# A change to a kernel

A Trainium2 kernel in Tile for eight cores. Each change is traced through the code before it is run; then its result is given, and at the end why.

## The inputs

From the reference program:

~~~python
kernel_name = 'mk_seq_preln_d1_jaxref_r8_23317b'
~~~

The reference program's inputs, by name, type and shape, before any split over the cores:

~~~text
L0_attn_hidden_states: bfloat16 [8, 256, 256]
L0_attn_Wq: bfloat16 [256, 256]
L0_attn_Wk: bfloat16 [256, 256]
L0_attn_Wv: bfloat16 [256, 256]
L0_attn_Wo: bfloat16 [256, 256]
L0_ffn_router_gate: bfloat16 [8, 256]
L0_ffn_expert_gate_up: bfloat16 [8, 256, 256]
L0_ffn_expert_down: bfloat16 [8, 128, 256]
~~~

## The kernel

This version passes the check below. Lines that stand in the diff are not repeated here, as marked.

~~~python
import numpy as np
import ml_dtypes
from concourse import mybir, bass
from concourse.libnrt import PhysicalAddress, get_dma_mask_from_physical, logical_to_physical_core_id
F32 = mybir.dt.float32
BF = mybir.dt.bfloat16
HF = mybir.dt.float16
I32 = mybir.dt.int32
A = mybir.AluOpType
AF = mybir.ActivationFunctionType
# ... lines 11 to 50 stand in the diff
    q = np.arange(256)
    out = np.zeros((128, 4 + 256), np.float32)
    out[:, 0] = 0.25 * (par == 0)
    out[:, 1] = 0.25 * (par == 1)
    out[:, 2] = -1.0 * (par == 0)
    out[:, 3] = -1.0 * (par == 1)
    out[:, 4:] = (1.0 / (q // 32 + 1 + 1e-6))[None, :]
    return out
def kernel(tc, ins, outs):
    nc = tc.nc
    V, S, T, G = nc.vector, nc.scalar, nc.tensor, nc.gpsimd
    ET = mybir.EngineType
    x_d = ins["L0_attn_hidden_states"]
    out = outs[0]
    cb_d = nc.inline_tensor(_consts(), name="cb_tab")
    cs_d = nc.inline_tensor(_safe_consts(), name="cs_tab")
    cf_d = nc.inline_tensor(_fconsts(), name="cf_tab")
    NCB = cb_d.shape[1]
    with (
        tc.sbuf_pool(name="sb", bufs=1) as sb,
        tc.psum_pool(name="ps", bufs=1) as ps,
        tc.manual_schedule(engines={ET.PE, ET.Activation, ET.DVE, ET.Pool}),
    ):
        def sct(shape=(128, 512), dt=F32, n="sc"):
            return ps.tile(list(shape), dt, name=n, tag="sc", bufs=8)
        def sbt(name, shape, dt=F32):
            return sb.tile([128] + list(shape), dt, name=name)
        S.preload_act_table_set("natural_log_exp_and_others")
        x = sbt("x", [2, 256], BF)
        cb = sbt("cb", [NCB], BF)
        cf = sbt("cf", [260])
        W = {n: sbt(n, [2, 256], BF) for n in ("Wq", "Wk", "Wv", "Wo")}
        def ldw(e, n):
            e.dma_start(out=W[n][:], in_=ins["L0_attn_" + n].rearrange("(c p) d -> p c d", p=128))
        nc.sync.dma_start(out=x[:], in_=x_d[0].rearrange("(t p) d -> p t d", p=128))
        nc.scalar.dma_start(out=cb[:, 0:256], in_=cb_d[:, 0:256])
        ldw(nc.sync, "Wk")
        ldw(nc.scalar, "Wq")
        ldw(nc.sync, "Wv")
        nc.sync.dma_start(out=cf[:], in_=cf_d[:, :])
        nc.sync.dma_start(out=cb[:, 256:], in_=cb_d[:, 256:])
        ldw(nc.sync, "Wo")
        wr = sb.tile([8, 256], BF, name="wr")
        nc.sync.dma_start(out=wr[:], in_=ins["L0_ffn_router_gate"][:, :])
        gu = sbt("gu", [8, 2, 256], BF)
        gud = ins["L0_ffn_expert_gate_up"].rearrange("e (c p) f -> p e c f", p=128)
        dn = sbt("dn", [8, 256], BF)
        for i in range(2):
# ... lines 99 to 110 stand in the diff
        V.memset(one[:], 1.0)
        def fill(n, tile):
            for _ in range(n):
                T.matmul(tile[:], z[:, 0:128], z[:], start=True, stop=True)
        pz = sct((128, 4, 128), n="x11")
        fill(7, pz)
        shift = sbt("shift", [1])
        G.memset(shift[:], SHIFT)
        mhalf = sbt("mhalf", [1])
# ... lines 120 to 127 stand in the diff
            p = wp[n] = sct((128, 2, 256), BF)
# ... lines 129 to 134 stand in the diff
            if split:
                o_ = WT[n][:].rearrange("p t c (g e) -> p (c g) t e", g=4)
                i_ = p[:].rearrange("p c (g t e) -> p (c g) t e", g=4, t=2)
# ... lines 138 to 160 stand in the diff
        kb = sbt("kb", [2, 2, 2, 128], HF)
        krm = sbt("krm", [2, 2, 8])
        kr = sbt("kr", [2, 8])
        v = [sbt(f"v{t}", [16, 16], HF) for t in range(2)]
        def norm1(t):
# ... lines 166 to 181 stand in the diff
                for c in range(2):
                    T.matmul(p[:, m, :], WT[n][:, m, c, :], src[:, c, :], start=c == 0, stop=c == 1)
            return p
        def values(t):
            p = sct((128, 256))
            for c in range(2):
                T.matmul(p[:], xTp[t][:, c, :], WT["Wv"][:, c].rearrange("p o e -> p (o e)"), start=c == 0, stop=c == 1)
# ... lines 189 to 196 stand in the diff
            )
        def kbound(t, eng):
            eng.tensor_copy(
                kb[:, t].rearrange("p r m (j k) -> p (r m j) k", j=4),
                krm[:, t].rearrange("p r m -> p (r m)")[:, :, None].broadcast_to([128, 16, 32]),
            )
        def qmask(t, r, pq):
# ... lines 204 to 216 stand in the diff
        def rows(g):
            return slice(32 * g, 32 * g + 32)
        def masked(qt, kt, g):
            return (qt, kt) == (0, 0) or (qt, kt) == (1, 1) and g > 1
        def mask_mm():
            p = sct((128, 4, 128))
            T.matmul(p[:], I, MASK[:, None, :].broadcast_to([128, 4, 128]), start=True, stop=False)
            return p
        def scores(qt, kt, gs):
            ss = {g: P.get(("s", qt, kt, g)) or (mask_mm() if masked(qt, kt, g) else sct((128, 4, 128))) for g in gs}
            for i in range(4):
                for g in gs:
                    T.matmul(ss[g][:, i, :], kT[rows(g), kt, i // 2, :], qm[rows(g), qt, i % 2, i // 2, :], start=not masked(qt, kt, g) and i == 0, stop=False)
            for i in range(4):
                for g in gs:
                    T.matmul(ss[g][:, i, :], kb[rows(g), kt, i % 2, i // 2, :], aq[rows(g), qt, i // 2, :], start=False, stop=i == 3)
            return ss
        def exps(qt, kt, g, s_):
            if masked(qt, kt, g):
                S.activation(E[4 * (qt + kt) + g][:], s_[:], AF.Exp)
            else:
                S.activation(E[4 * (qt + kt) + g][:], s_[:], AF.Exp, bias=shift[:])
# ... lines 239 to 274 stand in the diff
        ys = [sbt(f"y{t}", [256], BF) for t in range(2)]
        xT2 = [sbt(f"xT2{t}", [2, 128], HF) for t in range(2)]
        B = [sbt(f"B{t}", [8, 128], HF) for t in range(2)]
        h2 = [sbt(f"h2{t}", [8, 128], HF) for t in range(2)]
        rt = [(sbt(f"mxr{t}", [8]), sbt(f"nm{t}", [1]), sbt(f"th{t}", [8]), sbt(f"mk{t}", [8]), sbt(f"scr{t}", [8], HF)) for t in range(2)]
        ln2 = [bn(f"f{t}", [0]) for t in range(2)]
        hh = [[(sbt(f"sg{t}{q}", [4, 128], HF), sbt(f"h1{t}{q}", [4, 128], HF)) for q in range(2)] for t in range(2)]
# ... lines 282 to 289 stand in the diff
            st, mv, r = ln2[t]
            V.bn_aggr(mv[:, 0], st[:, 0])
        def add_eps(t):
            st, mv, r = ln2[t]
            V.tensor_scalar(r[:], mv[:, :, 1], 1e-5, None, A.add)
        def neg_mean(t):
            V.tensor_scalar(mh[t][:], ln2[t][1][:, 0, 0:1], -1.0, None, A.mult)
        def rstd(t):
            r = ln2[t][2]
            G.tensor_tensor(r[:], r[:], mhalf[:], A.pow)
        def diag(t):
            V.tensor_scalar(dg[t][:], I, ln2[t][2][:, 0:1], None, A.mult)
        def xpose2(t, p=None):
            p = sct((128, 2, 128))[:] if p is None else p
            for c in range(2):
                T.matmul(p[:, c, :], x1h[t][:, c * 128 : c * 128 + 128], dg[t][:], start=True, stop=False)
                T.matmul(p[:, c, :], mh[t][:, 0:1].broadcast_to([128, 128]), dg[t][:], start=False, stop=True)
            return p
        def logits(t, pl=None):
            pl = sct((128, 8))[:] if pl is None else pl
            for c in range(2):
                T.matmul(pl, xT2[t][:, c, :], WT["r"][:, c, :], start=c == 0, stop=c == 1)
            return pl
        def top2(t, pl):
            mx, nm, th, mk, sc = rt[t]
            V.max(mx[:], pl)
        def middle(t):
            mx, nm, th, mk, sc = rt[t]
            V.tensor_scalar(nm[:], mx[:, 0:1], mx[:, 1:2], -0.5, A.add, A.mult)
        def tanh(t, pl):
            mx, nm, th, mk, sc = rt[t]
            S.activation(th[:], pl, AF.Tanh, bias=nm[:])
        def keep(t, pl):
            mx, nm, th, mk, sc = rt[t]
            V.tensor_scalar(mk[:], pl, mx[:, 1:2], None, A.is_ge)
        def share(t):
            mx, nm, th, mk, sc = rt[t]
            V.scalar_tensor_tensor(sc[:], th[:], 1.0, mk[:], A.add, A.mult)
        def weights(t, q, pb=None):
            pb = sct((128, 4, 128)) if pb is None else pb
            for e in range(4):
                T.matmul(pb[:, e, :], rt[t][4][:, 4 * q + e : 4 * q + e + 1].broadcast_to([128, 128]), HALF, start=True, stop=True)
            return pb
        def wevac(t, q, pb):
            S.copy(B[t][:, 4 * q : 4 * q + 4], pb[:])
        def gate_up(t, q, s_, p=None):
            p = sct((128, 4, 128)) if p is None else p
            for i in range(4):
                for c in range(2):
                    T.matmul(p[:, i, :], gu[:, 4 * q + i, c, s_::2], xT2[t][:, c, :], start=c == 0, stop=c == 1)
            return p
        def silu(t, q, p):
            S.activation(hh[t][q][0][:], p[:], AF.Silu)
        def glu(t, q, p):
            sg, h1 = hh[t][q]
            V.tensor_tensor(h1[:], p[:], sg[:], A.mult)
        def prescale(t, q):
            sg = hh[t][q][0]
            G.tensor_tensor(sg[:], sg[:], B[t][:, 4 * q : 4 * q + 4], A.mult)
        def glu_scaled(t, q, p):
            V.tensor_tensor(h2[t][:, 4 * q : 4 * q + 4], p[:], hh[t][q][0][:], A.mult)
        def scale(t, q):
            V.tensor_tensor(h2[t][:, 4 * q : 4 * q + 4], hh[t][q][1][:], B[t][:, 4 * q : 4 * q + 4], A.mult)
# ... lines 353 to 376 stand in the diff
                G.tensor_copy(
                    qbd[rows(g), :, 2 * g : 2 * g + 2, :].rearrange("p t r q -> p r t q"), qm[rows(g), qt]
                )
            for kt in range(qt + 1):
                diag = kt == qt
                for g in range(4):
                    for r in range(2):
                        G.tensor_scalar(kbd[rows(g), :, 2 * g + r, :], kT[rows(g), kt], cf[rows(g), r : r + 1], None, A.mult)
                V.tensor_tensor(kv[:], qm[:, qt, 0], qm[:, qt, 1], A.add)
                V.tensor_scalar(kv[:], kv[:], 4.0, None, A.mult)
                for t in range(2):
                    for half in range(2):
                        T.matmul(p[:], kv[:, t, :], kbd[:, t, 4 * half : 4 * half + 4, :], start=True, stop=True)
                        mo = mx[:].rearrange("p (a t r) j -> p t a r j", t=2, r=2)[:, t, 2 * half : 2 * half + 2]
                        for a_ in range(2):
                            pa = p[:, 2 * a_ : 2 * a_ + 2, :]
                            if diag:
                                V.tensor_tensor(sm[:, 0:2], pa, MASKD[:, None, :].broadcast_to([128, 2, 128]), A.add)
                                pa = sm[:, 0:2]
                            V.tensor_reduce(mo[:, a_], pa.rearrange("p h (j k) -> p h j k", j=4), X, A.max)
                T.matmul(p[0:64, 0, :], mx[:].rearrange("p h j -> p (h j)"), I, start=True, stop=True)
                V.tensor_copy(mT[0:64], p[0:64, 0, :])
                V.tensor_tensor(
                    mbd[0:64], mT[0:64][:, None, :].broadcast_to([64, 16, 128]), delta[:, :, None].broadcast_to([64, 16, 128]), A.mult
                )
                for t in range(2):
                    for half in range(2):
                        T.matmul(p[:], kT[:, kt, t, :], qbd[:, t, 4 * half : 4 * half + 4, :], start=True, stop=False)
                        mb = mbd[0:64].rearrange("p (a t r) q -> p t a r q", t=2, r=2)[:, t, 2 * half : 2 * half + 2]
                        T.matmul(p[:], ind[0:64], mb, start=False, stop=True)
                        src = p[:]
                        if diag:
                            V.tensor_tensor(sm[:, 0:4], p[:], MASKT[:, None, :].broadcast_to([128, 4, 128]), A.add)
# ... lines 410 to 437 stand in the diff
        big = sbt("big", [128], BF)
# ... lines 439 to 445 stand in the diff
            T.matmul(pf[:], cnt[:, qt : qt + 1], one[:, 0:1], start=True, stop=True)
            V.tensor_copy(fi[qt][:], pf[:])
        def is_bad(qt):
            return nc.values_load(fi[qt][0:1, 0:1], min_val=0, max_val=128, skip_runtime_bounds_check_because="a count of at most 128 ones")
        cctx = tc.collective(replica_groups=[list(range(8))], shared_outs=[every[0][:], every[1][:]], sems=2)
        cc = cctx.__enter__()
        def to_rank0(arm, r):
            first = arm.logical - arm.logical % 8
            src, dst = (logical_to_physical_core_id(first + i, arm.node_id_4) for i in (r, 0))
            return PhysicalAddress.from_phys(dst, node_id=arm.node_id_4), get_dma_mask_from_physical(src, dst)
        def send(t):
            for arm in tc.SwitchCoreId([ET.Pool]):
                r = arm.logical % 8
                pa, mask = to_rank0(arm, r)
                cc.remote_dma(
                    every[t][:, r], ys[t][:], remote_sem=cc.sems[t], pid=pa.pnc, routing_id=pa.rid, dma_engine_mask=mask
                )
        def store(t):
            for arm in tc.SwitchCoreId([ET.Pool, ET.SP]):
                if arm.logical % 8 == 0:
                    cc.wait_inc(cc.sems[t], sum(to_rank0(arm, r)[1].bit_count() for r in range(8)), acquire=[every[t][:]])
                    nc.sync.dma_start(out=out[:, t * 128 : t * 128 + 128, :].rearrange("r p f -> p r f"), in_=every[t][:])
# ... lines 468 to 493 stand in the diff
            "IF0": branch0,
        }
        def group(key, f):
            for g, s_ in f.items():
                P["s", key // 10, key % 10, g] = s_
        ops["s10"] = lambda: group(10, scores(1, 0, (0, 1, 2, 3)))
        ops["s10a"] = lambda: group(10, scores(1, 0, (0, 1)))
        ops["s10b"] = lambda: group(10, scores(1, 0, (2, 3)))
        ops["s11a"] = lambda: group(11, scores(1, 1, (0, 1)))
        ops["s11b"] = lambda: group(11, scores(1, 1, (2, 3)))
        for qt, kt in ((0, 0), (1, 0), (1, 1)):
# ... lines 505 to 518 stand in the diff
            ops["na" + n] = lambda t=t: V.bn_aggr(ln1[1][:, t], ln1[0][:, t])
            ops["ln" + n] = lambda t=t: S.activation(ln1[2][:, t : t + 1], ln1[1][:, t, 1:2], AF.Ln, bias=eps[:])
# ... lines 521 to 545 stand in the diff
            ops["mh" + n] = lambda t=t: neg_mean(t)
# ... lines 547 to 560 stand in the diff
                m = f"{t}{q}"
                for kt in range(t + 1):
                    ops[f"mm{m}{kt}"] = lambda a=(t, q, kt): merge_part(*a)
                ops["gg" + m] = lambda a=(t, q): put(("g", *a), gate_up(*a, 0))
                ops["gu" + m] = lambda a=(t, q): put(("u", *a), gate_up(*a, 1))
                ops["sg" + m] = lambda a=(t, q): silu(*a, P[("g", *a)])
                ops["w" + m] = lambda a=(t, q): put(("w", *a), weights(*a))
                ops["b" + m] = lambda a=(t, q): wevac(*a, P[("w", *a)])
                ops["ps" + m] = lambda a=(t, q): prescale(*a)
                ops["gs" + m] = lambda a=(t, q): glu_scaled(*a, P[("u", *a)])
                ops["gl" + m] = lambda a=(t, q): glu(*a, P[("u", *a)])
# ... lines 572 to 593 stand in the diff
            top2(1, pl)
            middle(1)
            tanh(1, pl)
            keep(1, pl)
            share(1)
            for q in range(2):
                wevac(1, q, weights(1, q, tc_))
                silu(1, q, gate_up(1, q, 0, ta))
# ... lines 602 to 608 stand in the diff
~~~

## The check

Each version is built for the chip and then run in the instruction-level simulator with its race detector on. The run must end, and the outputs must be finite and agree with the reference within bounds. A version can fail by a data race, a semaphore race, a deadlock, NaN or inf, wrong values, a read of memory that it has not written, or a refusal by the build. The simulator fills memory that was never written with NaN and refuses most reads of bytes that still belong to an earlier tile. Tile gives a tile its slot at its first write; tiles of one tag take their slots in the order in which the code first writes them, while other ready work may be reordered; a deadlock over slots is found when the kernel is built.

## Change 1, to the kernel above

~~~diff
--- before.py
+++ after.py
@@ -11,40 +11,36 @@
 X = mybir.AxisListType.X
 SHIFT = 78.0
 TINY = 1e-37
-LIMIT = 1e33
+LIMIT = 1e30
 def input_shard_spec():
     return {"L0_attn_hidden_states": (("core_a", "core_b", "hbm"), None, None)}
 def _consts():
     p = np.arange(128)
     ident = np.eye(128, dtype=np.float32)
-    blk = (p[:, None] // 32) == (p[None, :] // 32)
-    cent = ident - blk.astype(np.float32) / 32.0
     mask = np.where(p[:, None] > p[None, :], -1e30, SHIFT).astype(np.float32)
     oh = np.zeros((128, 128), np.float32)
     oh[p // 32, p] = 1.0
-    up = np.zeros((128, 4, 4, 17), np.float32)
-    low = np.zeros((128, 4, 4, 17), np.float32)
+    up = np.zeros((128, 16, 4), np.float32)
+    low = np.zeros((128, 16, 4), np.float32)
     for i in range(4):
-        low[i, :, :, 16] = TINY
+        low[i] = TINY
         for j in range(4):
-            up[i, :, j, 16] = 1.0 if j > i else TINY
-    half = 0.5 * ident
-    cols = [ident, cent, mask, oh, up.reshape(128, 272), low.reshape(128, 272), half]
+            up[i, :, j] = 1.0 if j > i else TINY
+    kb = np.zeros((128, 4), np.float32)
+    kb[p, p // 32] = 1.0
+    cols = [ident, 0.5 * ident, mask, oh, up.reshape(128, 64), low.reshape(128, 64), kb]
     return np.concatenate(cols, axis=1).astype(ml_dtypes.bfloat16)
 def _safe_consts():
     p = np.arange(128)
     blk = (p[:, None] // 32) == (p[None, :] // 32)
     maskd = np.where(blk & (p[None, :] > p[:, None]), -1e30, 0.0)
     mask = np.where(p[:, None] > p[None, :], -1e30, 0.0)
-    up = np.zeros((128, 8, 4))
-    for j in range(4):
-        up[:, :, j] = (j > p // 32)[:, None]
     ind = np.zeros((128, 128))
     delta = np.zeros((128, 16))
     for r in range(64):
         ind[r, 32 * (r % 4) : 32 * (r % 4) + 32] = -1.0
         delta[r, r // 4] = 1.0
-    return np.concatenate([maskd, mask, up.reshape(128, 32), ind, delta], axis=1).astype(np.float32)
+    return np.concatenate([maskd, mask, ind, delta], axis=1).astype(np.float32)
 def _fconsts():
     p = np.arange(128)
     par = (p // 16) % 2
@@ -99,12 +95,12 @@
             nc.sync.dma_start(out=gu[:, 4 * i : 4 * i + 4], in_=gud[:, 4 * i : 4 * i + 4])
         nc.sync.dma_start(out=dn[:], in_=ins["L0_ffn_expert_down"].rearrange("e p f -> p e f"))
         I = cb[:, 0:128]
-        IC = cb[:, 0:256]
+        HALF = cb[:, 128:256]
         MASK = cb[:, 256:384]
         OH = cb[:, 384:512]
-        UP = cb[:, 512:784].rearrange("p (h c) -> p h c", h=4)
-        LOW = cb[:, 784:1056].rearrange("p (h c) -> p h c", h=4)
-        HALF = cb[:, 1056:1184]
+        UP = cb[:, 512:576]
+        LOW = cb[:, 576:640]
+        KB = cb[:, 640:644]
         z = sbt("z", [512], BF)
         V.memset(z[:], 0.0)
         one = sbt("one", [128], BF)
@@ -120,8 +116,9 @@
         G.memset(mhalf[:], -0.5)
         eps = sbt("eps", [1])
         G.memset(eps[:], 1e-5)
-        vbd = sbt("vbd", [2, 16, 4, 17], HF)
+        vbd = sbt("vbd", [2, 16, 4, 16], HF)
         G.memset(vbd[:, 0], 0.0)
+        G.memset(vbd[:, 1], 0.0)
         WT = {}
         wp = {}
         def weight_mm(n):
@@ -129,6 +126,8 @@
             for c in range(2):
                 for o in range(2):
                     T.transpose(p[:, c, o * 128 : o * 128 + 128], W[n][:, o, c * 128 : c * 128 + 128], I)
+        def copy(e, o_, i_):
+            S.copy(o_, i_) if e == "A" else V.tensor_copy(o_, i_)
         def weight_ev(n, split, eng):
             p = wp[n]
             WT[n] = sbt(n + "T", [2, 2, 128], BF)
@@ -138,23 +137,14 @@
             else:
                 o_ = WT[n][:].rearrange("p c o e -> p c (o e)")
                 i_ = p[:]
-            if eng is S:
-                S.copy(o_, i_)
-            else:
-                V.tensor_copy(o_, i_)
+            copy(eng, o_, i_)
         def bn(n, srcs):
             k = len(srcs)
             st, mv, r = sbt("st" + n, [k, 6]), sbt("mv" + n, [k, 2]), sbt("rs" + n, [k])
             return st, mv, r
         ln1 = bn("a", [0, 1])
-        for j in range(4):
-            G.memset(vbd[32 * j : 32 * j + 32, 0, :, j, 16:17], 1.0)
-        G.memset(vbd[:, 1], 0.0)
-        for j in range(4):
-            G.memset(vbd[32 * j : 32 * j + 32, 1, :, j, 16:17], 1.0)
         xn1 = [sbt(f"xna{t}", [256], HF) for t in range(2)]
         xTp = [sbt(f"xTp{t}", [2, 128], HF) for t in range(2)]
-        xTc = [sbt(f"xTc{t}", [2, 128], HF) for t in range(2)]
         qm = sbt("qm", [2, 2, 2, 128], HF)
         aq = sbt("aq", [2, 2, 128], HF)
         kT = sbt("kT", [2, 2, 128], HF)
@@ -166,16 +156,10 @@
             st, mv, r = ln1
             V.tensor_scalar(xn1[t][:], x[:, t, :], mv[:, t, 0:1], r[:, t : t + 1], A.subtract, A.mult)
         def xpose(t):
-            ps_ = [sct((128, 2, 128)) for _ in range(2)]
-            for s_ in range(2):
-                for c in range(2):
-                    T.matmul(
-                        ps_[s_][:, c, :], xn1[t][:, c * 128 : c * 128 + 128], cb[:, 128 - 128 * s_ : 256 - 128 * s_], start=True, stop=True
-                    )
-            return ps_
-        def xevac(t, ps_):
-            V.tensor_copy(xTc[t][:], ps_[0][:])
-            S.copy(xTp[t][:], ps_[1][:])
+            p = sct((128, 2, 128))
+            for c in range(2):
+                T.matmul(p[:, c, :], xn1[t][:, c * 128 : c * 128 + 128], I, start=True, stop=True)
+            return p
         def proj(n, src):
             p = sct((128, 2, 128))
             for m in range(2):
@@ -189,8 +173,8 @@
             return p
         def kmax(t, pk):
             V.tensor_reduce(kr[:, t], pk[:].rearrange("p m (j k) -> p (m j) k", j=4), X, A.max, apply_absolute_value=True)
-        def kcopy(t, pk):
-            V.tensor_copy(kT[:, t], pk[:])
+        def kcopy(e, t, pk):
+            copy(e, kT[:, t], pk[:])
         def kmask(t):
             V.tensor_tensor(
                 krm[:, t], kr[:, t][:, None, :].broadcast_to([128, 2, 8]), cf[:, 2:4, None].broadcast_to([128, 2, 8]), A.mult
@@ -204,13 +188,13 @@
             S.activation(qm[:, t, r], pq[:], AF.Copy, scale=cf[:, r : r + 1])
         def qabs(t, pq):
             S.activation(aq[:, t], pq[:], AF.Abs, scale=0.25)
-        def vcopy(t, pv):
-            V.tensor_copy(v[t][:], pv[:].rearrange("p (h d) -> p h d", d=16))
+        def vcopy(e, t, pv):
+            copy(e, v[t][:], pv[:].rearrange("p (h d) -> p h d", d=16))
         def vblocks(t):
             for j in range(4):
-                G.tensor_copy(vbd[32 * j : 32 * j + 32, t, :, j, 0:16], v[t][32 * j : 32 * j + 32])
+                G.tensor_copy(vbd[32 * j : 32 * j + 32, t, :, j, :], v[t][32 * j : 32 * j + 32])
         O = [sbt(f"O{t}", [2, 4, 256], HF) for t in range(2)]
-        R = sbt("R", [3, 2, 8, 4])
+        R = sbt("R", [3, 2, 32])
         merged = [sbt(f"m{t}", [2, 128], HF) for t in range(2)]
         E = [sbt(f"e{i}", [4, 128], BF) for i in range(12)]
         x1 = [None, None]
@@ -239,36 +223,34 @@
         def causal(g):
             e = E[8 + g]
             G.affine_select(out=e[:], in_=e[:], pattern=[[0, 4], [1, 128]], compare_op=A.is_ge, fill=0.0, base=0, channel_multiplier=-1)
-        def sums(qt, kt, g):
-            o = sct((128, 4, 128))
-            T.matmul(o[:, :, 0:68], OH, UP if kt == qt else LOW, start=True, stop=False)
+        def totals(qt, kt, s_):
+            T.matmul(s_[:], OH, UP if kt == qt else LOW, start=True, stop=True)
+        def sums(qt, kt, g, o, s_):
+            gp, b = g // 2, g % 2
             for i in range(4):
-                T.matmul(
-                    o[:, i, 0:68], E[4 * (qt + kt) + g][:, i, :],
-                    vbd[:, kt, 4 * g + i].rearrange("p j e -> p (j e)"), start=False, stop=i == 3,
-                )
-            return o
-        def blocks(o):
-            return o[:, :, 0:68].rearrange("p h (j e) -> p h j e", e=17)
-        def recip(qt, kt, g, o):
-            V.reciprocal(R[:, qt + kt, g // 2, 4 * (g % 2) : 4 * (g % 2) + 4], blocks(o)[:, :, :, 16])
-        def divide(qt, kt, g, o):
+                e, h = E[4 * (qt + kt) + g][:, i, :], 4 * b + i
+                T.matmul(o[:, h], e, vbd[:, kt, 8 * gp + h].rearrange("p j e -> p (j e)"), start=True, stop=True)
+                T.matmul(s_[:, gp, 4 * h : 4 * h + 4], e, KB, start=False, stop=True, skip_group_check=True)
+        def recip(qt, kt, gp, s_):
+            V.reciprocal(R[:, qt + kt, gp], s_[:, gp])
+        def divide(qt, kt, gp, o):
             V.tensor_tensor(
-                O[qt][:, kt].rearrange("p j (g h d) -> p g h j d", g=4, h=4)[:, g],
-                blocks(o)[:, :, :, 0:16],
-                R[:, qt + kt, g // 2, 4 * (g % 2) : 4 * (g % 2) + 4, :, None].broadcast_to([128, 4, 4, 16]), A.mult,
+                O[qt][:, kt].rearrange("p j (g h d) -> p g h j d", g=2, h=8)[:, gp],
+                o[:].rearrange("p h (j d) -> p h j d", j=4),
+                R[:, qt + kt, gp].rearrange("p (h j) -> p h j", j=4)[:, :, :, None].broadcast_to([128, 8, 4, 16]), A.mult,
             )
-        def merge_mm(qt, pm, gp, kt):
+        def merge_mm(qt, pm, gp, kt, first):
             for j in range(4):
                 T.matmul(
                     pm[:, gp, :], O[qt][:, kt, j, gp * 128 : gp * 128 + 128], I,
-                    start=(kt, j) == (0, 0), stop=(kt, j) == (qt, 3),
+                    start=first and j == 0, stop=True, skip_group_check=True,
                 )
         def merge(qt, pm):
             rn = cf[:, 4 + 128 * qt : 4 + 128 * qt + 128]
             V.tensor_tensor(merged[qt][:], pm, rn[:, None, :].broadcast_to([128, 2, 128]), A.mult)
+        def residual(qt):
+            T.matmul(x1[qt], I, x[:, qt, :], start=True, stop=False)
         def project(qt):
-            T.matmul(x1[qt], I, x[:, qt, :], start=True, stop=False)
             for gp in range(2):
                 T.matmul(x1[qt], merged[qt][:, gp, :], WT["Wo"][:, gp].rearrange("p o e -> p (o e)"), start=False, stop=gp == 1)
         every = [sbt(f"every{t}", [8, 256], BF) for t in range(2)]
@@ -282,8 +264,8 @@
         x1h = [sbt(f"x1h{t}", [256], HF) for t in range(2)]
         dg = [sbt(f"dg{t}", [128], HF) for t in range(2)]
         mh = [sbt(f"mh{t}", [1], HF) for t in range(2)]
-        def half(t):
-            S.copy(x1h[t][:], x1[t])
+        def half(e, t):
+            copy(e, x1h[t][:], x1[t])
         def stats(t):
             V.bn_stats(ln2[t][0][:, 0], x1[t])
         def aggr(t):
@@ -353,24 +335,22 @@
         def down(t, q):
             for e in range(4 * q, 4 * q + 4):
                 T.matmul(x1[t], h2[t][:, e, :], dn[:, e, :], start=False, stop=e == 7, skip_group_check=True)
-        cs = sbt("cs", [432])
+        cs = sbt("cs", [400])
         MASKD, MASKT = cs[:, 0:128], cs[:, 128:256]
-        UPT = cs[:, 256:288].rearrange("p (h j) -> p h j", j=4)
         ind = sbt("ind", [128], BF)
-        delta = cs[0:64, 416:432]
+        delta = cs[0:64, 384:400]
         sm = sbt("sm", [8, 128])
         mbd = sbt("mbd", [16, 128], BF)
         mx = sbt("mx", [16, 4], BF)
         mT = sbt("mT", [128], BF)
-        sS = sbt("sS", [8, 4])
         qbd = sbt("qbd", [2, 8, 128], HF)
         kbd = sbt("kbd", [2, 8, 128], HF)
         osum = sbt("osum", [256])
         on = sbt("on", [256], HF)
         kv = sbt("kv", [2, 128], HF)
-        def attention_true_max(qt, p, o):
+        def attention_true_max(qt, p, o, so):
             nc.sync.dma_start(out=cs[:], in_=cs_d[:, :])
-            V.tensor_copy(ind[:], cs[:, 288:416])
+            V.tensor_copy(ind[:], cs[:, 256:384])
             G.memset(qbd[:], 0.0)
             G.memset(kbd[:], 0.0)
             for g in range(4):
@@ -410,28 +390,19 @@
                             src = sm[:, 0:4]
                         for a_ in range(2):
                             S.activation(E[4 * (qt + kt) + 2 * half + a_][:, 2 * t : 2 * t + 2], src[:, 2 * a_ : 2 * a_ + 2], AF.Exp)
+                totals(qt, kt, so)
                 for gp in range(2):
                     for b in range(2):
-                        for i in range(4):
-                            T.matmul(
-                                o[b][:, i, 0:68], E[4 * (qt + kt) + 2 * gp + b][:, i, :],
-                                vbd[:, kt, 8 * gp + 4 * b + i].rearrange("p j e -> p (j e)"), start=True, stop=True,
-                            )
-                        so = blocks(o[b])[:, :, :, 16]
-                        sb_ = sS[:, 4 * b : 4 * b + 4]
-                        if diag:
-                            V.tensor_tensor(sb_, so, UPT[:, 0:4], A.add)
-                        else:
-                            V.tensor_copy(sb_, so)
-                        V.reciprocal(R[:, qt + kt, gp, 4 * b : 4 * b + 4], sb_)
-                    for b in range(2):
-                        divide(qt, kt, 2 * gp + b, o[b])
+                        sums(qt, kt, 2 * gp + b, o, so)
+                    recip(qt, kt, gp, so)
+                    divide(qt, kt, gp, o)
             V.tensor_reduce(osum[:], O[qt][:, 0 : qt + 1].rearrange("p k j f -> p f k j"), mybir.AxisListType.XY, A.add)
             V.tensor_copy(on[:], osum[:])
             pm = p[:, 0:2, :]
             for gp in range(2):
                 T.matmul(pm[:, gp, :], on[:, gp * 128 : gp * 128 + 128], I, start=True, stop=True)
             merge(qt, pm)
+            residual(qt)
             project(qt)
         fi = [sb.tile([1, 1], I32, name=f"fi{t}") for t in range(2)]
         cnt = sbt("cnt", [2], BF)
@@ -439,7 +410,7 @@
         def check(qt):
             n = 64 * (qt + 1)
             V.tensor_scalar(
-                big[:, 0:n], R[:, qt : 2 * qt + 1].rearrange("p a b c d -> p (a b c d)"), LIMIT, None, A.is_ge, A.max, accum_out=cnt[:, qt : qt + 1]
+                big[:, 0:n], R[:, qt : 2 * qt + 1].rearrange("p a b c -> p (a b c)"), LIMIT, None, A.is_ge, A.max, accum_out=cnt[:, qt : qt + 1]
             )
         def check2(qt):
             pf = sct((1, 1))
@@ -468,26 +439,34 @@
         P = {}
         def put(k, v_):
             P[k] = v_
-        def pr(t):
+        def rx(t):
             x1[t] = sct((128, 256), n="x10")[:] if t == 0 else pz[:, 0:2, :].rearrange("p a b -> p (a b)")
-            project(t)
+            residual(t)
         def wr_mm():
             p = P["wr"] = sct((128, 2, 8), BF)
             for c in range(2):
                 T.transpose(p[:, c, :], wr[:, c * 128 : c * 128 + 128], I[0:8, 0:8])
         WT["r"] = sbt("WrT", [2, 8], BF)
         def merge_part(t, gp, kt):
-            if (gp, kt) == (0, 0):
+            first = ("m", t) not in P
+            if first:
                 P["m", t] = sct((128, 2, 128))
-            merge_mm(t, P["m", t], gp, kt)
+            merge_mm(t, P["m", t], gp, kt, first)
+        def sums_of(qt, kt, g):
+            n = (qt, kt, g // 2)
+            if ("t", qt, kt) not in P:
+                P["t", qt, kt] = sct((128, 2, 32))
+                totals(qt, kt, P["t", qt, kt])
+            if ("o", *n) not in P:
+                P[("o", *n)] = sct((128, 8, 64))
+            sums(qt, kt, g, P[("o", *n)], P["t", qt, kt])
         def branch0():
             bad = is_bad(0)
             with tc.If(bad > 0, preferred_fallthrough_block=False):
-                fo = [sct((128, 4, 128)) for _ in range(2)]
-                attention_true_max(0, pz, fo)
+                attention_true_max(0, pz, sct((128, 8, 64)), pz[:, 0, 0:64].rearrange("p (a b) -> p a b", a=2))
         ops = {
             "wr_mm": wr_mm,
-            "wre": lambda: V.tensor_copy(WT["r"][:], P["wr"][:]),
+            "wre": lambda e: copy(e, WT["r"][:], P["wr"][:]),
             "pre": lambda: P.update({("s", 0, 0, g): mask_mm() for g in range(4)}),
             "s00": lambda: scores(0, 0, (0, 1, 2, 3)),
             "tl": lambda: S.preload_act_table_set("silu_and_others"),
@@ -505,14 +484,16 @@
             for g in range(4):
                 n = f"{qt}{kt}{g}"
                 ops["e" + n] = lambda a=(qt, kt, g): exps(*a, P[("s", *a)])
-                ops["su" + n] = lambda a=(qt, kt, g): put(("o", *a), sums(*a))
-                ops["rc" + n] = lambda a=(qt, kt, g): recip(*a, P[("o", *a)])
-                ops["dv" + n] = lambda a=(qt, kt, g): divide(*a, P[("o", *a)])
+                ops["su" + n] = lambda a=(qt, kt, g): sums_of(*a)
+            for gp in range(2):
+                n = f"{qt}{kt}{gp}"
+                ops["rc" + n] = lambda a=(qt, kt, gp): recip(*a, P["t", a[0], a[1]])
+                ops["dv" + n] = lambda a=(qt, kt, gp): divide(*a, P[("o", *a)])
         for g in range(4):
             ops[f"af{g}"] = lambda g=g: causal(g)
-        for w, e in ("kD", "qA", "vA", "oD"):
+        for w in "kqvo":
             ops[f"W{w}m"] = lambda w=w: weight_mm("W" + w)
-            ops[f"W{w}e"] = lambda w=w, e=e: weight_ev("W" + w, w in "kq", S if e == "A" else V)
+            ops[f"W{w}e"] = lambda e, w=w: weight_ev("W" + w, w in "kq", e)
         for t in range(2):
             n = str(t)
             ops["nb" + n] = lambda t=t: V.bn_stats(ln1[0][:, t], x[:, t, :])
@@ -521,25 +502,25 @@
             ops["le" + n] = lambda t=t: S.activation(ln1[2][:, t : t + 1], ln1[2][:, t : t + 1], AF.Exp, scale=-0.5)
             ops["xn" + n] = lambda t=t: norm1(t)
             ops["xp" + n] = lambda t=t: put(("x", t), xpose(t))
-            ops["xTc" + n] = lambda t=t: V.tensor_copy(xTc[t][:], P["x", t][0][:])
-            ops["xTp" + n] = lambda t=t: S.copy(xTp[t][:], P["x", t][1][:])
+            ops["xTp" + n] = lambda e, t=t: copy(e, xTp[t][:], P["x", t][:])
             ops["pq" + n] = lambda t=t: put(("q", t), proj("Wq", xTp[t]))
-            ops["pk" + n] = lambda t=t: put(("k", t), proj("Wk", xTc[t]))
+            ops["pk" + n] = lambda t=t: put(("k", t), proj("Wk", xTp[t]))
             ops["pv" + n] = lambda t=t: put(("v", t), values(t))
             ops["qa" + n] = lambda t=t: qmask(t, 0, P["q", t])
             ops["qb" + n] = lambda t=t: qmask(t, 1, P["q", t])
             ops["qc" + n] = lambda t=t: qabs(t, P["q", t])
             ops["kr" + n] = lambda t=t: kmax(t, P["k", t])
-            ops["kt" + n] = lambda t=t: kcopy(t, P["k", t])
+            ops["kt" + n] = lambda e, t=t: kcopy(e, t, P["k", t])
             ops["km" + n] = lambda t=t: kmask(t)
             ops["kb" + n] = lambda t=t: kbound(t, V)
-            ops["v" + n] = lambda t=t: vcopy(t, P["v", t])
+            ops["v" + n] = lambda e, t=t: vcopy(e, t, P["v", t])
             ops["vb" + n] = lambda t=t: vblocks(t)
             ops["ck" + n] = lambda t=t: check(t)
             ops["cm" + n] = lambda t=t: check2(t)
             ops["mg" + n] = lambda t=t: merge(t, P["m", t][:])
-            ops["pr" + n] = lambda t=t: pr(t)
-            ops["xh" + n] = lambda t=t: half(t)
+            ops["rx" + n] = lambda t=t: rx(t)
+            ops["pr" + n] = lambda t=t: project(t)
+            ops["xh" + n] = lambda e, t=t: half(e, t)
             ops["bn" + n] = lambda t=t: stats(t)
             ops["ag" + n] = lambda t=t: aggr(t)
             ops["ep" + n] = lambda t=t: add_eps(t)
@@ -547,14 +528,14 @@
             ops["pw" + n] = lambda t=t: rstd(t)
             ops["dg" + n] = lambda t=t: diag(t)
             ops["xp2" + n] = lambda t=t: put(("x2", t), xpose2(t))
-            ops["xe" + n] = lambda t=t: S.copy(xT2[t][:], P["x2", t])
+            ops["xe" + n] = lambda e, t=t: copy(e, xT2[t][:], P["x2", t])
             ops["rl" + n] = lambda t=t: put(("l", t), logits(t))
             ops["mx" + n] = lambda t=t: top2(t, P["l", t])
             ops["nm" + n] = lambda t=t: middle(t)
             ops["th" + n] = lambda t=t: tanh(t, P["l", t])
             ops["mk" + n] = lambda t=t: keep(t, P["l", t])
             ops["sh" + n] = lambda t=t: share(t)
-            ops["y" + n] = lambda t=t: S.copy(ys[t][:], x1[t])
+            ops["y" + n] = lambda e, t=t: copy(e, ys[t][:], x1[t])
             ops["send" + n] = lambda t=t: send(t)
             ops["store" + n] = lambda t=t: store(t)
             for q in range(2):
@@ -572,22 +553,24 @@
                 ops["sl" + m] = lambda a=(t, q): scale(*a)
                 ops["dn" + m] = lambda a=(t, q): down(*a)
         order = (
-            "nb0 Wkm na0 ln0 Wqm le0 nb1 Wvm na1 ln1 le1 xn0 xp0 Wqe Wke Wve xn1 xp1 xTc0 pk0 xTp0 pq0 xTp1 xTc1 kr0 km0 kt0 "
-            "pv0 pre qc0 v0 qa0 kb0 vb0 pq1 pk1 qb0 qa1 kr1 qc1 s00 e000 km1 kt1 wr_mm wre e001 su000 kb1 e003 rc000 e002 pv1 "
-            "v1 su001 vb1 dv000 Wom Woe su003 rc003 su002 qb1 s10b s10a rc002 dv003 dv002 s11a e103 e101 rc001 ck0 dv001 "
-            "su103 rc103 e111 cm0 su101 rc101 dv101 af1 mm000 mm010 e102 su102 mg0 su111 dv103 e110 rc111 pr0 rc102 e100 "
-            "dv111 af0 IF0 xh0 dv102 su110 bn0 s11b ag0 e112 rc110 ep0 dv110 mh0 su100 rc100 e113 pw0 su112 dg0 tl xp20 su113 "
-            "dv100 rc112 dv112 rc113 dv113 mm100 xe0 mm101 ck1 mm110 mm111 mg1 gg01 pr1 rl0 gu00 sg01 mx0 nm0 xh1 bn1 ag1 cm1 "
-            "gg00 ep1 gu01 th0 mk0 sg00 sh0 mh1 w00 pw1 dg1 b00 xp21 ps00 xe1 w01 rl1 mx1 gg10 b01 gg11 ps01 nm1 th1 mk1 sh1 "
-            "gs00 gu10 sg10 w11 w10 sg11 b11 gs01 dn00 gl10 dn01 b10 y0 send0 gu11 sl10 dn10 gl11 sl11 dn11 y1 store0"
+            "nb0 na0 ln0 le0 Wkm nb1 na1 xn0 Wke:D ln1 le1 Wqm Wqe:A xn1 xp0 xTp0:D Wvm xp1 xTp1:A pq0 qb0 pk0 Wve:D "
+            "pq1 kr0 qc0 qa0 pre km0 qc1 qb1 kt0:D pv0 pk1 qa1 kb0 v0:A kr1 kt1:A s00 km1 e001 wr_mm wre:D kb1 pv1 Wom "
+            "vb0 v1:D Woe:D e002 e003 s11a su002 su001 vb1 su003 e000 rc001 su000 s10b e111 rc000 af1 dv001 s10a e110 "
+            "su111 af0 e103 su110 dv000 su103 e102 mm000 e100 ck0 mm010 rc110 dv110 mg0 su102 su100 e101 su101 rc101 "
+            "rc100 cm0 dv101 s11b e113 dv100 rx0 e112 pr0 IF0 su113 tl su112 rx1 bn0 ag0 rc111 ep0 pw0 dv111 mm100 "
+            "mm110 mh0 mm101 mm111 dg0 ck1 mg1 xh0:A xp20 cm1 pr1 xe0:A rl0 mx0 gg01 gu00 bn1 nm0 th0 ag1 ep1 mh1 mk0 "
+            "gg00 sg01 sh0 w01 xh1:A pw1 b01 dg1 w00 sg00 xp21 ps01 gu01 b00 xe1:D rl1 mx1 nm1 gg10 gs01 th1 ps00 gu10 "
+            "sg10 mk1 gl10 gg11 sg11 gu11 sh1 gs00 gl11 w10 b10 w11 b11 sl10 dn00 dn01 y0:A send0 sl11 dn10 dn11 y1:A"
         )
         for n in order.split():
-            ops[n]()
+            n, _, e = n.partition(":")
+            ops[n](e) if e else ops[n]()
         bad = is_bad(1)
         with tc.If(bad > 0, preferred_fallthrough_block=False):
             ta, tb, tc_ = [sct((128, 4, 128)) for _ in range(3)]
-            attention_true_max(1, ta, (tb, tc_))
-            for f in (half, stats, aggr, add_eps, neg_mean, rstd, diag):
+            attention_true_max(1, ta, tb[:].rearrange("p a (b c) -> p (a b) c", c=64), ta[:, 0, 0:64].rearrange("p (a b) -> p a b", a=2))
+            half("A", 1)
+            for f in (stats, aggr, add_eps, neg_mean, rstd, diag):
                 f(1)
             S.copy(xT2[1][:], xpose2(1, ta[:, 0:2, :]))
             pl = logits(1, tb[:, 0, 0:8])
@@ -602,7 +585,8 @@
                 glu(1, q, gate_up(1, q, 1, tb))
                 scale(1, q)
                 down(1, q)
-        S.copy(ys[1][:], x1[1])
+            S.copy(ys[1][:], x1[1])
         send(1)
+        store(0)
         store(1)
         cctx.__exit__(None, None, None)
~~~

### Trace

1. The diff, in order.
 - Constants: `LIMIT` goes 1e33→1e30. `cent` and the 17-wide `up`/`low` go; `up`, `low` become (128,16,4) and `kb` (128,4) is new.
 - `_safe_consts` drops `up`; the views `HALF`, `UP`, `LOW` move and `KB` is new.
 - `vbd` becomes [2,16,4,16], without the ones column. A `copy(e, ...)` helper picks the engine.
 - `xTc` is removed; `xpose` makes one tile instead of two.
 - `R` becomes [3,2,32]. `totals`/`sums`/`recip`/`divide` use a value bank `o` and a sums bank `s_`.
 - `merge_mm` starts once per bank; `residual` is split from `project`.
 - `cs` becomes 400 wide; `attention_true_max` gets `so`.
 - `rx`, `sums_of`, the ops table and the order string are new. Tag `sc` (8 banks) is affected.
 - The `S.copy` to `ys[1]` moves into the If; `store(0)` moves after `send(1)`.

2. Constant offsets. The columns are 128+128+128+128+64+64+4 = 644. `UP = cb[:, 512:576]`, `LOW` 576:640 and `KB` 640:644 match. `HALF` at 128:256 is `0.5 * ident`. The two loads, 0:256 and 256:, cover everything. `_safe_consts` gives 128+128+128+16 = 400, with `ind` at 256:384 and `delta` at 384:400; both slices agree. `UPT` and `sS` have no printed user left.

3. Is dropping the centring a wrong value? `cent` subtracted the mean key of a 32-key block, a constant per query within that block. Each block is normalised by its own sum, so the ratio is unchanged. The bound comes from `kmax` of the same uncentred `pk`, so it still bounds the scores. A sum below 1e-30 sends the tile to the fallback, and TINY = 1e-37 is far below that. Values hold.

4. Sums algebra. `totals` writes OH.T @ UP: row p//32 = i, column (head, j) gets 1 if j > i, else TINY. Its 64 moving columns go to `s_[:]` of [2,32]; `fill` likewise writes a [4,128] tile from a flat 512. `sums` then adds e.T @ KB at `s_[:, gp, 4*h : 4*h + 4]`, h = 4b+i. For g=0, i=0 that is columns 0–3 of gp 0; for g=3, i=3 it is h=7, columns 28–31 of gp 1. All 64 columns are covered. E and KB are both bf16.

5. Does a `start=True` on `o` wipe the partial sums? The Trainium skill's PSUM page says `first_mm` clears the bits of the whole 2 KiB bank. `o` is 8×64 fp32 = 2048 bytes, a full bank, and `s_` is a different tile with its own bank. Within `o`, each `o[:, h]` is one complete matmul, so clearing its neighbours' bits loses nothing. `s_` has one `start=True`, in `totals`, and later adds find the bits set.

6. A shared bank in the fallback: `so` is `pz[:, 0, 0:64]`, in the bank used as `p`. `totals(qt, kt, so)` comes after the last reads of `p`, by the `MASKT` adds (or, off the diagonal, by the exps), and `p` is next written in the following kt or at `pm`, after both `recip` calls. `o` is another tile (`sct((128, 8, 64))`, or `tb` viewed as [8,64]). In the second branch `ta` and `tb` play the same parts. No overlap of live data.

7. `merge_mm` with one start. For t=1 the trips are mm100, mm110, mm101, mm111. mm100 with j=0 clears the bank. mm110's first matmul lacks start, finds its columns' bits clear and overwrites; the rest add. For t=0, mm000 then mm010 do the same. This is the skill's idiom of `first_mm` only on the first matmul issued there, with disjoint columns, so the sums are right.

8. `divide` shapes: output p h j d = 8,4,16 out of O[j][g h d]; `o` is 8,4,16; R broadcasts to 8,4,16. One tensor comes from PSUM, the other from SBUF. `check` sees 64(qt+1) elements: R[:,0:1] is 64, R[:,1:3] is 128. These match `big[:, 0:n]`.

9. Could the slots deadlock? Live tiles of `sc` by the new order, `pz` always counted:
 - Through `pq1`: pz,q0,k0,q1 = 4; after qa0, 3; `pre` makes 7; kt0 6; pv0 7; pk1 8 (pz,q1,four s,v0,k1). qa1, v0 and kt1 bring it to 5.
 - e001 4, wr_mm 5, wre 4, pv1 5, Wom 6, v1 and Woe 4, e002 and e003 2.
 - s11a 4; su002 takes t00 and o001: 6; su001 7; e000 6; s10b 8; e111 7; rc000 ends t00: 6; dv001 5; s10a 7; e110 6.
 - su111 takes t11 and o110: 8; e103 7; dv000 6; su103 8; e102 7; mm000 8; e100 7; dv110 6; mg0 5.
 - su100 6; e101 5; rc100 4; cm0 transient 5; dv101 3; s11b 5; e113 4; dv100 3; rx0 4; e112 3; IF0 adds one: 4.
 - The FFN part peaks at 6, at gu01 and again at gg10 and gu10.
 The maximum is 8, and each release used precedes the allocation in program order, so this closes.

10. Reads before writes in the order.
 - su002, su003 precede rc001; su000, su001 precede rc000. su110, su111 precede rc110; su102, su103 precede rc101; su100, su101 precede rc100; su112, su113 precede rc111.
 - af1 precedes su111 and af0 precedes su110. vb0 precedes su002; vb1 precedes the first kt=1 sum, su111. Both `vbd` halves are zeroed first.
 - kt1, km1, kb1 precede s11a. dv000 precedes mm000; dv001 precedes mm010; all dv1xx precede mm100.
 - pw0 before dg0; xh0, mh0, dg0 before xp20; xh1, dg1 before xp21. ps01 (after sg01, b01) before gs01; ps00 before gs00; sl10, sl11 after b10, b11.
 - Every op taking `e` carries a suffix: Wke, Wqe, Wve, Woe, xTp, kt, v, wre, xh, xe, y. No missing argument.

11. rc001 reads `s_[:, 1]` on VectorE just before su000 writes `s_[:, 0]` on TensorE in the same bank. Could they collide? The skill makes that pair an error if simultaneous. Tile serialises two engines on one bank within a tensor, and `s_` is one tile, so they are ordered.

12. `pz` reuse. IF0 uses `pz` as scratch and `rx1` comes after it in the order, so x1[1] starts fresh with `start=True`. x1[0] exists through rx0 before IF0, whose branch calls `residual` then `project` to rebuild it. ck1 and mg1 precede pr1; bn1 follows.

13. Tail. `y1:A` writes ys[1] before the If, and the branch rewrites it after its `down` calls; `send(1)` follows both. `store(0)` waits on `cc.sems[0]`, `store(1)` on `cc.sems[1]`. Every core issues both sends ahead of any wait, so no core's wait blocks its own send.

14. Weighing. No certain fault was found. The tightest points are the four places at 8 live banks, covered by step 9, and the riskiest new access is the `start=False` accumulation into `s_`, closed by `totals`' single `start=True` in its own bank. Remaining doubt lies in checks of accumulation groups, which these matmuls skip with `skip_group_check=True`. The forecast is a pass.

Verdict before the run: it passes the check (chance of passing: 87 in 100).

### Result

The version passed the check.

## Why change 1 passed

A near version deadlocked:

~~~text
concourse.bass_interp.DeadlockException: Deadlock detected!
Tile sc_535 (needed by I-533, BassTileConditionalBlock from kernel.py::465) is waiting for a slot of tag 'sc' (without tag= or offset=, a tile's tag is its name) of pool 'ps' (bufs=8); only 7 of that tag's slots are held (by sc_474, sc_476, sc_497, sc_498, sc_517, x10_406, x11_129), but this control-flow block can't start until as many are free as its body uses.
If the tiles on a line above must be live at the same time, raise bufs= for their tag or give some of them another tag.
[cut]
~~~

From that version to this one (the hunks that bear on the fault; 6 others are left out):

~~~diff
--- before.py
+++ after.py
@@ -457,12 +458,11 @@
                 P["t", qt, kt] = sct((128, 2, 32))
                 totals(qt, kt, P["t", qt, kt])
-            last = ("o", *n) in P
-            if not last:
+            if ("o", *n) not in P:
                 P[("o", *n)] = sct((128, 8, 64))
-            sums(qt, kt, g, P[("o", *n)], P["t", qt, kt], last)
+            sums(qt, kt, g, P[("o", *n)], P["t", qt, kt])
         def branch0():
             bad = is_bad(0)
             with tc.If(bad > 0, preferred_fallthrough_block=False):
-                attention_true_max(0, pz, sct((128, 8, 64)), sct((128, 2, 32)))
+                attention_true_max(0, pz, sct((128, 8, 64)), pz[:, 0, 0:64].rearrange("p (a b) -> p a b", a=2))
         ops = {
             "wr_mm": wr_mm,
@@ -554,13 +554,12 @@
                 ops["dn" + m] = lambda a=(t, q): down(*a)
         order = (
-            "nb0 Wkm na0 ln0 le0 nb1 Wqm Wke:A na1 xn0 xp0 xTp0:A Wvm Wqe:D pk0 pq0 Wve:D ln1 kr0 le1 kt0:A pv0 km0 "
-            "qc0 qa0 pre v0:D qb0 kb0 s00 vb0 xn1 xp1 xTp1:D e000 wr_mm wre:D e001 Wom pk1 su000 Woe:D su001 pq1 kr1 "
-            "km1 e002 rc000 su002 e003 dv000 su003 rx0 qa1 rc001 pv1 qb1 dv001 mm000 qc1 s10b kt1:A ck0 v1:A mm010 cm0 "
-            "e102 s10a vb1 e103 e100 su102 mg0 pr0 su103 kb1 s11a rc101 e101 su100 IF0 e111 e110 su101 dv101 bn0 af1 "
-            "af0 ag0 ep0 xh0:A s11b su111 pw0 mh0 rc100 su110 e112 dv100 su112 dg0 xp20 e113 tl rc110 dv110 su113 "
-            "rc111 dv111 rx1 mm100 mm101 ck1 mm110 xe0:A rl0 mx0 nm0 mm111 mg1 th0 cm1 mk0 gg01 pr1 sh0 w01 bn1 sg01 "
-            "b01 w00 ag1 ep1 pw1 b00 mh1 gg00 sg00 ps01 xh1:D dg1 gu01 xp21 gs01 xe1:A ps00 gu00 rl1 mx1 gg11 nm1 gg10 "
-            "sg11 gu10 gs00 gu11 th1 mk1 sh1 sg10 gl10 w10 b10 w11 gl11 sl10 b11 dn00 dn01 y0:A send0 sl11 dn10 dn11 "
-            "y1:A"
+            "nb0 na0 ln0 le0 Wkm nb1 na1 xn0 Wke:D ln1 le1 Wqm Wqe:A xn1 xp0 xTp0:D Wvm xp1 xTp1:A pq0 qb0 pk0 Wve:D "
+            "pq1 kr0 qc0 qa0 pre km0 qc1 qb1 kt0:D pv0 pk1 qa1 kb0 v0:A kr1 kt1:A s00 km1 e001 wr_mm wre:D kb1 pv1 Wom "
+            "vb0 v1:D Woe:D e002 e003 s11a su002 su001 vb1 su003 e000 rc001 su000 s10b e111 rc000 af1 dv001 s10a e110 "
+            "su111 af0 e103 su110 dv000 su103 e102 mm000 e100 ck0 mm010 rc110 dv110 mg0 su102 su100 e101 su101 rc101 "
+            "rc100 cm0 dv101 s11b e113 dv100 rx0 e112 pr0 IF0 su113 tl su112 rx1 bn0 ag0 rc111 ep0 pw0 dv111 mm100 "
+            "mm110 mh0 mm101 mm111 dg0 ck1 mg1 xh0:A xp20 cm1 pr1 xe0:A rl0 mx0 gg01 gu00 bn1 nm0 th0 ag1 ep1 mh1 mk0 "
+            "gg00 sg01 sh0 w01 xh1:A pw1 b01 dg1 w00 sg00 xp21 ps01 gu01 b00 xe1:D rl1 mx1 nm1 gg10 gs01 th1 ps00 gu10 "
+            "sg10 mk1 gl10 gg11 sg11 gu11 sh1 gs00 gl11 w10 b10 w11 b11 sl10 dn00 dn01 y0:A send0 sl11 dn10 dn11 y1:A"
         )
         for n in order.split():
~~~

The tightest resource is tag `sc`, eight slots. The deciding rule comes from the message: a control-flow block cannot start until as many slots are free as its body uses.

In the near version, `kernel.py::465` counts out to the `tc.If` in `branch0`. Its body took `sct((128, 8, 64))` and `sct((128, 2, 32))`, two slots. Seven were held. By that version's order, likely these were `pz` (`x11_129`), `x10_406`, two `s11a` tiles, the sums tile of (1,0), and value tiles o101 and o100. The last five still have readers (`e110`, `e111`, `dv101`, `rc100`, `dv100`) after `IF0`, and the block itself uses `pz` and `x10`, so nothing could free the second slot.

Two changes of the passing version bear on this. `branch0` puts the sums in `pz[:, 0, 0:64]`, so the body needs one slot. The order places `IF0` after `e112`, where only `pz`, the (1,1) sums tile and `x10` are held: 3 + 1 = 4. By count either edit alone would fit: 7 + 1 = 8, or 3 + 2 = 5 (neither run).

The sharing is sound because `totals` writes that corner after the `MASKT` adds have read `p`, and `p` is rewritten only after both `recip` calls. Elsewhere the order reaches eight and never exceeds it.

On a chip. No chip run of this version is shown, and a pass in the simulator leaves that open.

The trace in hindsight. The forecast was right. Step 9 decided it: its running counts recount correctly, and "IF0 adds one: 4" is the figure in which the near version failed. Step 6 supports it by showing `so` may share the bank of `p`.

Step 14 is false in "the four places at 8 live banks": step 9's own list has five, `pk1`, `s10b`, `su111`, `su103` and `mm000`. Step 9 also leaves out the last `tc.If`, which takes three slots beside `pz`, four in all; the last reader of `x10`, `y0`, stands before it.

The result settles, for the simulator on the paths that ran, the doubt about accumulation-group checks with `skip_group_check=True`. No step names a second fault.

To carry over. When a reordered schedule moves a Tile conditional block, or its body gains PSUM tiles, add all slots the body takes to those held by tiles whose last readers come in or after the block, and compare with `bufs`.
